# A change to a kernel

A Trainium2 kernel in Tile. Each change is traced through the code before it is run; then its result is given, and at the end why.

## The inputs

From the reference program:

~~~python
kernel_name = 'mk_recurrent_d1_jaxref_r4_d0d26a'
~~~

The reference program's inputs, by name, type and shape:

~~~text
L0_attn_x: float32 [16, 512, 256]
L0_attn_v_w: float32 [256, 256]
L0_attn_v_b: float32 [256]
L0_attn_out_w: float32 [256, 256]
L0_attn_out_b: float32 [256]
L0_attn_qmod_w: float32 [256, 16]
L0_attn_qmod_b: float32 [16]
L0_attn_kmod_w: float32 [256, 16]
L0_attn_kmod_b: float32 [16]
L0_attn_gate_w: float32 [256, 256]
L0_attn_gate_b: float32 [256]
L0_attn_mod_w: float32 [256, 128]
L0_attn_mod_b: float32 [128]
L0_attn_mod_basis: float32 [8, 16, 16]
L0_attn_freqs: float32 [16, 16, 8, 2]
L0_attn_amps: float32 [16, 16, 8]
L0_attn_phases: float32 [16, 16, 8]
L0_attn_cq_w: float32 [256, 128]
L0_attn_ck_w: float32 [256, 128]
L0_attn_ffn_w1: float32 [256, 1024]
L0_attn_ffn_b1: float32 [1024]
L0_attn_ffn_w2: float32 [1024, 256]
L0_attn_ffn_b2: float32 [256]
L0_attn_ln1_g: float32 [256]
L0_attn_ln1_b: float32 [256]
L0_attn_ln2_g: float32 [256]
L0_attn_ln2_b: float32 [256]
L0_ffn_w_gate: float32 [704, 256]
L0_ffn_w_up: float32 [704, 256]
L0_ffn_w_down: float32 [256, 704]
~~~

## The kernel

This version passes the check below.

~~~python
import math
from contextlib import ExitStack
import numpy as np
import concourse.bass as bass
import concourse.tile as tile
from concourse import mybir
from concourse.masks import make_identity
from concourse._compat import with_exitstack
F32 = mybir.dt.float32
I32 = mybir.dt.int32
F32R = mybir.dt.float32r
AF = mybir.ActivationFunctionType
ALU = mybir.AluOpType
AX = mybir.AxisListType
PSUM = bass.MemoryType.PSUM
DRAM = bass.MemoryType.DRAM
B, S, D = 16, 512, 256
H, M, W, R = 16, 16, 8, 8
HD = D // H
I_FF = 704
D_FF = 4 * D
ALPHA, MIX, STEP_A = 3.0, 0.15, 6.0
P = 128
NT = S // P
NC = D // P
CR = 8
SLOT = 32
VS = HD + 1
KS = 4 * CR + 4
KM = KS + 2
RV = 640
NEG = -1.0e30
LN_EPS = 1e-5
ROUND = 12582912.0
TURN = 6.283185
LEVEL = 6291456.0
EXPONENT = 0x7F800000
UNDER = 1.0 + 2.0**-22
@with_exitstack
def tile_block(ctx: ExitStack, tc: tile.TileContext, a: dict, pos: bass.AP, win: bass.AP, out: bass.AP):
    nc = tc.nc
    in_order = mybir.DependencyInfo(mybir.DependencyClass.NoSync, mybir.DependencyReason.DATA)
    class InOrder:
        def __init__(self, engine, fixed):
            self.engine, self.fixed, self.last = engine, fixed, None
        def follow(self, i):
            if self.fixed:
                if self.last is not None:
                    tc.add_manual_dep(i.ins, self.last.name, in_order, reason="order of an engine")
                self.last = i.ins
            return i
        def __getattr__(self, name):
            op = getattr(self.engine, name)
            return lambda *args, **kw: self.follow(op(*args, **kw))
    pe, dve = InOrder(nc.tensor, True), InOrder(nc.vector, False)
    def row_to_partitions(pool, src, n, name, eng=None):
        t = pool.tile([P, n], F32, name=name, tag=name)
        (eng or nc.sync).dma_start(out=t, in_=src.partition_broadcast(P))
        return t
    keep = ctx.enter_context(tc.tile_pool(name="keep", bufs=1))
    dram = ctx.enter_context(tc.tile_pool(name="scratch", bufs=1, space=DRAM))
    rstd = [keep.tile([P, NT], F32, name=f"rs{b}", tag=f"rs{b}") for b in range(B)]
    nmr = [keep.tile([P, NT], F32, name=f"nmr{b}", tag=f"nmr{b}") for b in range(B)]
    ident = keep.tile([P, P], F32, name="ident", tag="ident")
    make_identity(nc, ident)
    mhalf = keep.tile([P, NT], F32, name="mhalf", tag="mhalf")
    nc.gpsimd.memset(mhalf, -0.5)
    rv = dram.tile([B, H, RV], F32, name="rv", tag="rv")
    sb = ctx.enter_context(tc.tile_pool(name="sb", bufs=1))
    ps_m = ctx.enter_context(tc.tile_pool(name="ps_m", bufs=1, space=PSUM))
    ps_s = ctx.enter_context(tc.tile_pool(name="ps_s", bufs=1, space=PSUM))
    ps_c = ctx.enter_context(tc.tile_pool(name="ps_c", bufs=1, space=PSUM))
    ps = ctx.enter_context(tc.tile_pool(name="ps", bufs=3, space=PSUM))
    def load_x(b, t=None):
        if t is None:
            t = sb.tile([P, NT, D + 2], F32, name=f"x_{b}", tag="x", bufs=2)
        nc.sync.dma_start(out=t[:, :, :D], in_=a["x"][b].rearrange("(t p) d -> p t d", p=P))
        return t
    def statistics(mv, src):
        st = sb.tile([P, nc.vector.BN_STATS_DIM], F32, name="st", tag="st", bufs=2)
        dve.bn_stats(st, src)
        dve.bn_aggr(mv, st)
    def inverse_deviation(rs, var):
        nc.gpsimd.tensor_scalar(rs, var, LN_EPS, None, ALU.add)
        nc.gpsimd.tensor_tensor(rs, rs, mhalf[:, : rs.shape[1]], ALU.pow)
    def statistics_of(b, x):
        for t in range(NT):
            statistics(x[:, t, D : D + 2], x[:, t, :D])
        inverse_deviation(rstd[b], x[:, :, D + 1])
        nc.gpsimd.tensor_scalar(nmr[b], x[:, :, D], -1.0, None, ALU.mult)
        nc.gpsimd.tensor_tensor(nmr[b], nmr[b], rstd[b], ALU.mult)
    def layernorm(src, mean, rs, gain, bias):
        dve.scalar_tensor_tensor(src, src, mean, gain, ALU.subtract, ALU.mult)
        dve.scalar_tensor_tensor(src, src, rs, bias, ALU.mult, ALU.add)
    x_first = load_x(0)
    FR = 2 * 32 + H
    pos_sb = sb.tile([FR, S], F32, name="pos_sb", tag="ct0")
    fr = sb.tile([FR, M * W], F32, name="fr", tag="xqT")
    fr2 = sb.tile([H, M * W, 2], F32, name="fr2", tag="sl", bufs=2)
    dve.memset(pos_sb, 0.0)
    dve.memset(fr, 0.0)
    nc.sync.dma_start(out=fr2, in_=a["freqs"].rearrange("h m w c -> h (m w) c"))
    nc.sync.dma_start(out=fr[64:FR, :], in_=a["phases"].rearrange("h m w -> h (m w)"))
    for c in range(3):
        nc.sync.dma_start(out=pos_sb[32 * c : 32 * c + H, :], in_=pos[c].partition_broadcast(H))
    wq = keep.tile([P, NC, P], F32, name="wq", tag="wq")
    wk = keep.tile([P, NC, P], F32, name="wk", tag="wk")
    wm = keep.tile([P, NC, 64], F32, name="wm", tag="wm")
    m_bias = keep.tile([64, 1], F32, name="m_bias", tag="m_bias")
    wv = keep.tile([P, NC, D], F32, name="wv", tag="wv")
    wo = keep.tile([P, NC, D], F32, name="wo", tag="wo")
    nc.gpsimd.memset(wm, 0.0)
    nc.gpsimd.memset(m_bias, 0.0)
    for w, name in ((wq, "cq_w"), (wk, "ck_w")):
        nc.scalar.dma_start(out=w, in_=a[name].rearrange("(c p) n -> p c n", p=P))
    for at, name in ((0, "qmod"), (32, "kmod")):
        nc.scalar.dma_start(out=wm[:, :, at : at + H], in_=a[name + "_w"].rearrange("(c p) n -> p c n", p=P))
        nc.scalar.dma_start(out=m_bias[at : at + H, :], in_=a[name + "_b"].rearrange("(h o) -> h o", o=1))
    nc.scalar.dma_start(out=wv, in_=a["v_w"].rearrange("(c p) n -> p c n", p=P))
    NF = D_FF // P
    w1 = keep.tile([P, NC, D_FF], F32, name="w1", tag="w1")
    w2 = keep.tile([P, NF, D], F32, name="w2", tag="w2")
    fb1 = keep.tile([P, NF], F32, name="fb1", tag="fb1")
    sums = keep.tile([P, P], F32R, name="sums", tag="sums")
    rows = keep.tile([P, 3, D], F32R, name="rows", tag="rows")
    NI = (I_FF + P - 1) // P
    i_rows = [min(P, I_FF - i * P) for i in range(NI)]
    wgT = keep.tile([P, NC, I_FF], F32, name="wgT", tag="wgT")
    wuT = keep.tile([P, NC, I_FF], F32, name="wuT", tag="wuT")
    wdT = keep.tile([P, NI, D], F32, name="wdT", tag="wdT")
    v_aug = [keep.tile([P, NT, H, VS], F32, name=f"va{i}", tag=f"va{i}") for i in range(2)]
    def fp4_stages(dst, src, n, width):
        nb = width // 16
        widest = 2 * D if width <= 2 * D else I_FF
        def temporary(name, columns):
            return sb.tile([P, widest // columns], F32, name=f"{name}{widest}", tag=f"{name}{widest}")[
                :n, : width // columns
            ]
        amax, scale, inv = (temporary(x, 16) for x in ("amax", "scale", "inv"))
        def blocks(t):
            return t.rearrange("p (n k) -> p n k", k=16)
        def per_block(t):
            return t.unsqueeze(2).to_broadcast([n, nb, 16])
        dve.tensor_reduce(amax, blocks(src), AX.X, ALU.max, apply_absolute_value=True)
        dve.tensor_scalar(inv, amax, UNDER / 6.0, UNDER * 1e-12, ALU.mult, ALU.max)
        dve.reciprocal(inv, inv)
        nc.gpsimd.tensor_tensor(blocks(dst), blocks(src), per_block(inv), ALU.mult)
        nc.gpsimd.tensor_scalar(scale, amax, 1.0 / 6.0, 1e-12, ALU.mult, ALU.max)
        yield
        m = sb.tile([P, I_FF], F32, name="m", tag="m")[:n, :width]
        dve.tensor_scalar(m.bitcast(I32), dst.bitcast(I32), EXPONENT, None, ALU.bitwise_and)
        dve.tensor_scalar(m, m, 1.0, LEVEL, ALU.max, ALU.mult)
        yield
        dve.tensor_tensor(dst, dst, m, ALU.add)
        yield
        dve.tensor_tensor(dst, dst, m, ALU.subtract)
        nc.gpsimd.tensor_tensor(blocks(dst), blocks(dst), per_block(scale), ALU.mult)
    def fp4(dst, src, n, width):
        for _ in fp4_stages(dst, src, n, width):
            pass
    def bank(name):
        return ps.tile([P, 512], F32, name=name, tag="mm")
    mm = pe.matmul
    def turn(dst, src, one=ident):
        pe.transpose(dst, src, one)
    mask = sb.tile([P, S], F32, name="mask", tag="mask")
    nc.gpsimd.memset(mask, 0.0)
    nc.gpsimd.affine_select(
        out=mask[:, S - P :], in_=mask[:, S - P :], pattern=[[-1, P]], compare_op=ALU.is_ge, fill=NEG,
        base=P - 1, channel_multiplier=-1,
    )
    q_d = [dram.tile([H, KS, S], F32, name=f"q_d{i}", tag=f"q_d{i}") for i in range(2)]
    k_d = [dram.tile([H, KM, S], F32, name=f"k_d{i}", tag=f"k_d{i}") for i in range(2)]
    units = sb.tile([2 * H, S], F32, name="units", tag="junk")
    dve.memset(units, 1.0)
    own = 4 * CR
    for i in range(2):
        for image, at in ((q_d[i], own + 2), (k_d[i], own), (k_d[i], own + 4)):
            nc.sync.dma_start(out=image[:, at : at + 2, :], in_=units)
    cp = ps_c.tile([P, S], F32, name="cp", tag="cp")
    dve.memset(cp, 0.0)
    xns, vas, gates = {}, {}, {}
    later = []
    def caught_up():
        while later:
            later.pop(0)()
    SHARED = (((0, 0),), ((1, 0), (3, 384)), ((2, 0),))
    def biased(acc, i, lhs, rhs):
        mm(acc, sums, rows[:, i, :], start=True, stop=False)
        for c in range(len(lhs)):
            mm(acc, lhs[c], rhs[c], start=False, stop=(c == len(lhs) - 1))
    def project(b, x):
        xn = sb.tile([P, NT, D], F32, name=f"xn_{b}", tag="xn", bufs=3)
        xns[b] = xn
        for t in range(NT):
            nc.scalar.activation(
                xn[:, t, :], x[:, t, :D], AF.Identity, bias=nmr[b][:, t : t + 1], scale=rstd[b][:, t : t + 1]
            )
        xnT = sb.tile([P, NC, S], F32, name=f"xnT_{b}", tag="xnT")
        for c in range(NC):
            tp = bank(f"xtp_{b}_{c}")
            for t in range(NT):
                turn(tp[:, t * P : (t + 1) * P], xn[:, t, c * P : (c + 1) * P])
            if b == 0:
                nc.scalar.activation(xnT[:, c, :], tp, AF.Copy, accum_out=pooled_first[:, c : c + 1])
            else:
                nc.scalar.copy(xnT[:, c, :], tp)
            yield 0.43
        def halves(name, tag):
            return tuple(
                sb.tile([P, S], F32R, name=f"{name}_{half}_{b}", tag=t, bufs=n)
                for half, t, n in (("hi", "hi", 2), ("lo", tag, 1))
            )
        def split(acc, hi, lo, flip, scale, bias, places):
            step = slice(None, None, -1) if flip else slice(None)
            if bias is None:
                nc.scalar.activation(hi[:, step], acc, AF.Copy, scale=scale)
                op, by = ALU.mult, scale
            else:
                nc.scalar.activation(hi[:, step], acc, AF.Identity, bias=bias)
                op, by = ALU.add, bias
            def rest():
                dve.scalar_tensor_tensor(lo[:, step], acc, by, hi[:, step].bitcast(F32), op, ALU.subtract)
                for half, to in zip((hi, lo), places):
                    for place in to:
                        nc.sync.dma_start(out=place, in_=half.bitcast(F32))
            later.append(rest)
        def projected(w, n):
            acc = bank(f"qk_{b}_{w.name}")
            for c in range(NC):
                mm(acc[:n], w[:, c, :], xnT[:, c, :], start=(c == 0), stop=(c == NC - 1))
            return acc
        qi, ki = q_d[b % 2], k_d[b % 2]
        def content(image, *which):
            return [image[:, CR * i : CR * (i + 1), :] for i in which]
        acc = projected(wq, P)
        split(acc, *halves("q", "hT" if b > 1 else "lo"), True, MIX / math.sqrt(8.0), None, (content(qi, 0, 1), content(qi, 2, 3)))
        yield 1.71
        acc = projected(wk, P)
        split(acc, *halves("k", "lo"), False, 1.0, None, (content(ki, 0, 2), content(ki, 1, 3)))
        yield 1.71
        acc = projected(wm, 64)
        hi, lo = halves("m", "lo")
        for p0, image, at, flip in ((0, qi, own, True), (32, ki, own + 2, False)):
            part = slice(p0, p0 + H)
            split(acc[part], hi[part], lo[part], flip, 1.0, m_bias[part, :], [[image[:, at + i, :]] for i in range(2)])
        yield 1.71
        va = v_aug[b % 2]
        vas[b] = va
        for t in range(NT):
            vp = bank(f"vp_{b}_{t}")
            biased(
                vp[:, :D], 0, [xnT[:, c, t * P : (t + 1) * P] for c in range(NC)], [wv[:, c, :] for c in range(NC)]
            )
            nc.scalar.copy(va[:, t, :, 0:HD], vp[:, :D].rearrange("p (h d) -> p h d", d=HD))
            yield 0.96
    def operands(b, g):
        qs, ks = [], []
        for pair in range(2):
            qT = sb.tile([P, S], F32R, name=f"qT_{b}_{g}_{pair}", tag="qT", bufs=4)
            kT = sb.tile([P, S], F32R, name=f"kT_{b}_{g}_{pair}", tag="kT", bufs=4)
            for i in range(2):
                h = 4 * g + 2 * pair + i
                nc.sync.dma_start(out=qT[64 * i : 64 * i + KS, :].bitcast(F32), in_=q_d[b % 2][h])
                nc.sync.dma_start(out=kT[64 * i : 64 * i + KM, :].bitcast(F32), in_=k_d[b % 2][h])
            qs.append(qT)
            ks.append(kT)
        mx = sb.tile([P, 4, NT], F32, name=f"mx_{b}_{g}", tag="mx", bufs=2)
        return qs, ks, mx
    def maxima(b, g, ops, step, pair):
        qs, ks, mx = ops
        acc = ps_m.tile([P, 2, S], F32, name=f"ms_{b}_{g}_{pair}_{step}", tag="ms")
        for t, at in SHARED[step]:
            n = S - t * P
            for i in range(2):
                p0 = 64 * i
                mm(
                    acc[:, i, at : at + n],
                    qs[pair][p0 : p0 + KS, t * P : (t + 1) * P],
                    ks[pair][p0 : p0 + KS, :n],
                    start=True,
                    stop=True,
                    skip_group_check=True,
                )
        for t, at in SHARED[step]:
            n = S - t * P
            for i in range(2):
                junk = sb.tile([P, S], F32, name=f"junk_{b}_{g}_{pair}_{i}_{t}", tag="junk")
                dve.tensor_tensor_reduce(
                    junk[:, :n], acc[:, i, at : at + n], mask[:, S - n :], 1.0, -3.0e38, ALU.add, ALU.max,
                    mx[:, 2 * pair + i, t : t + 1],
                )
    def subtracted(b, g, ops):
        qs, ks, mx = ops
        n = 4 * NT
        mp = bank(f"mp_{b}_{g}")
        turn(mp[:n, :P], mx.rearrange("p h t -> p (h t)"))
        hi = sb.tile([n, P], F32R, name=f"mhi_{b}_{g}", tag="mhi")
        lo = sb.tile([n, P], F32R, name=f"mlo_{b}_{g}", tag="mlo")
        nc.scalar.activation(hi, mp[:n, :P], AF.Copy, scale=-1.0)
        dve.scalar_tensor_tensor(lo, mp[:n, :P], -1.0, hi.bitcast(F32), ALU.mult, ALU.subtract)
        for pair in range(2):
            for i, half in enumerate((hi, lo)):
                nc.sync.dma_start(
                    out=qs[pair][KS + i :: 64, :].bitcast(F32).rearrange("h (t p) -> h t p", p=P),
                    in_=half[2 * pair * NT : 2 * (pair + 1) * NT, :].bitcast(F32),
                )
    def table_of(b, g):
        table = sb.tile([P, 4, S], F32, name=f"table_{b}_{g}", tag="table", bufs=2)
        line = rv[b, 4 * g, :]
        nc.sync.dma_start(out=table, in_=bass.AP(line.tensor, line.offset, [[1, P], [RV, 4], [1, S]]))
        return table
    def weights(b, g, ops, table, where, step, pair):
        qs, ks, mx = ops
        width = sum(S - j * P for j, at in SHARED[step])
        if pair == 0:
            pr = sb.tile([P, 4, width], F32, name=f"pr_{b}_{g}_{step}", tag=f"pr{step}", bufs=2 if step == 0 else 1)
            for j, at in SHARED[step]:
                where[j] = pr[:, :, at : at + S - j * P]
            where[NT + step] = pr
        pr = where[NT + step]
        acc = ps_s.tile([P, 2, S], F32, name=f"ws_{b}_{g}_{pair}_{step}", tag="ws")
        for j, at in SHARED[step]:
            n = S - j * P
            for i in range(2):
                p0 = 64 * i
                mm(
                    acc[:, i, at : at + n],
                    ks[pair][p0 : p0 + KM, j * P : (j + 1) * P],
                    qs[pair][p0 : p0 + KM, :n],
                    start=True,
                    stop=True,
                    skip_group_check=True,
                )
        nc.scalar.activation(pr[:, 2 * pair : 2 * pair + 2, :], acc[:, :, :width], AF.Exp)
        mine = slice(2 * pair, 2 * pair + 2)
        for j, at in SHARED[step]:
            part = where[j][:, mine, :]
            nc.gpsimd.tensor_tensor(part, part, table[:, mine, j * P :], ALU.mult)
    def context(b, g, where):
        for j in range(NT):
            n = S - j * P
            for i in range(4):
                mm(
                    cp[SLOT * i : SLOT * i + VS, :n],
                    vas[b][:, j, 4 * g + i, :],
                    where[j][:, i, :],
                    start=(j == 0),
                    stop=(j == NT - 1),
                    skip_group_check=True,
                )
        ct = sb.tile([P, S], F32, name=f"ct_{b}_{g}", tag=f"ct{g}")
        nc.scalar.copy(ct[:, ::-1], cp)
        return ct
    def output(b, h, cts, half, mv):
        cTs = {}
        def normal(t):
            tp = bank(f"ctp_{b}_{t}").rearrange("p (h s) -> p h s", s=SLOT)
            for g in range(H // 4):
                turn(tp[:, 4 * g : 4 * g + 4, :].rearrange("p h s -> p (h s)"), cts[g][:, t * P : (t + 1) * P])
            rinv = sb.tile([P, H], F32, name=f"rinv_{b}_{t}", tag="rinv", bufs=2)
            dve.reciprocal(rinv, tp[:, :, HD])
            cx = sb.tile([P, H, HD], F32, name=f"cx_{b}_{t}", tag="cx", bufs=3)
            dve.tensor_tensor(cx, tp[:, :, 0:HD], rinv.unsqueeze(2).to_broadcast([P, H, HD]), ALU.mult)
            return cx.rearrange("p h d -> p (h d)")
        def turned(t, cx):
            t2 = bank(f"ct2_{b}_{t}")
            for c in range(NC):
                turn(t2[:, c * P : (c + 1) * P], cx[:, c * P : (c + 1) * P])
            cTs[t] = sb.tile([P, D], F32, name=f"cT_{b}_{t}", tag="cx", bufs=3)
            nc.scalar.copy(cTs[t], t2[:, :D])
        def product(t):
            op = bank(f"op_{b}_{t}")
            cT = cTs[t]
            biased(op[:, :D], 1, [cT[:, c * P : (c + 1) * P] for c in range(NC)], [wo[:, c, :] for c in range(NC)])
            later.append(lambda: add(t, op))
        def add(t, op):
            dve.tensor_tensor(h[:, t, :], op[:, :D], h[:, t, :], ALU.add)
            statistics(mv[:, t, :], h[:, t, :])
        first, second = 2 * half, 2 * half + 1
        cx = normal(first)
        yield 0.43
        cx2 = normal(second)
        yield 0.43
        turned(first, cx)
        yield 0.21
        turned(second, cx2)
        yield 0.21
        product(first)
        yield 0.96
        product(second)
        yield 0.96
    def normalised(b, h, half, mv):
        rs = sb.tile([P, 2], F32, name=f"rs1_{b}_{half}", tag="rs1")
        inverse_deviation(rs, mv[:, 2 * half : 2 * half + 2, 1])
        for i in range(2):
            t = 2 * half + i
            layernorm(h[:, t, :], mv[:, t, 0:1], rs[:, i : i + 1], g1, b1)
            yield
    def turned_h(b, h, half):
        hT = sb.tile([P, NC, 2 * P], F32, name=f"hT_{b}_{half}", tag="hT")
        tp = bank(f"htp_{b}_{half}")
        for c in range(NC):
            for t in range(2):
                turn(tp[:, (2 * c + t) * P : (2 * c + t + 1) * P], h[:, 2 * half + t, c * P : (c + 1) * P])
        nc.scalar.copy(hT.rearrange("p c t -> p (c t)"), tp)
        return hT
    def expand(b, half, hT):
        acts = []
        for f in range(NF):
            fp = bank(f"f1_{b}_{half}_{f}")
            for c in range(NC):
                mm(fp[:, : 2 * P], w1[:, c, f * P : (f + 1) * P], hT[:, c, :], start=(c == 0), stop=(c == NC - 1))
            act = sb.tile([P, 2 * P], F32, name=f"act_{b}_{half}_{f}", tag="act", bufs=NF + 2)
            nc.scalar.activation(act, fp[:, : 2 * P], AF.Gelu, bias=fb1[:, f : f + 1])
            acts.append(act)
        return acts
    def contract(b, h, half, acts, mv):
        def add(t, f2):
            dve.tensor_tensor(h[:, t, :], f2[:, :D], h[:, t, :], ALU.add)
            statistics(mv[:, t, :], h[:, t, :])
        for t in range(2 * half, 2 * half + 2):
            f2 = bank(f"f2_{b}_{t}")
            at = (t % 2) * P
            mm(f2[:, :D], sums, rows[:, 2, :], start=True, stop=False)
            for f in range(NF):
                mm(f2[:, :D], acts[f][:, at : at + P], w2[:, f, :], start=False, stop=(f == NF - 1))
                if f % 2:
                    yield 0.88
            later.append(lambda t=t, f2=f2: add(t, f2))
    def finish(b, h, half, mv, gated):
        rs = sb.tile([P, 2], F32, name=f"rs2_{b}_{half}", tag="rs2")
        inverse_deviation(rs, mv[:, 2 * half : 2 * half + 2, 1])
        for i in range(2):
            t = 2 * half + i
            layernorm(h[:, t, :], mv[:, t, 0:1], rs[:, i : i + 1], g2, b2)
            xr = sb.tile([P, D], F32, name=f"xr_{b}_{t}", tag="xr", bufs=1)
            nc.sync.dma_start(out=xr, in_=a["x"][b, t * P : (t + 1) * P, :])
            gt = gated[:, t, :]
            nc.gpsimd.tensor_tensor(gt, gt, h[:, t, :], ALU.mult)
            nc.gpsimd.tensor_tensor(gt, gt, xr, ALU.add)
            nc.sync.dma_start(out=out[b, t * P : (t + 1) * P, :], in_=gt)
            yield
    HI = I_FF // 2
    def quantised(b, t, count):
        xq = sb.tile([P, 2, D], F32, name=f"xq_{b}_{t}", tag="xq", bufs=2)
        src = xns[b][:, t : t + count, :].rearrange("p t d -> p (t d)")
        return xq, fp4_stages(xq.rearrange("p t d -> p (t d)")[:, : count * D], src, P, count * D)
    def turned_x(b, t, xq):
        xq = xq[:, t % 2, :]
        tp = bank(f"xqtp_{b}_{t}")
        for c in range(NC):
            turn(tp[:, c * P : (c + 1) * P], xq[:, c * P : (c + 1) * P])
        xqT = sb.tile([P, D], F32, name=f"xqT_{b}_{t}", tag="xqT")
        nc.scalar.copy(xqT, tp[:, :D])
        return xqT
    def hidden(b, t, xqT):
        hid = sb.tile([P, I_FF], F32, name=f"hid_{b}_{t}", tag="hid", bufs=2)
        def halves():
            for s in range(2):
                cut = slice(s * HI, (s + 1) * HI)
                if s == 1:
                    both = ps_s.tile([P, 2, S], F32, name=f"gu_{b}_{t}", tag="ws")
                    gp, up = both[:, 0, :], both[:, 1, :]
                else:
                    gp, up = bank(f"gp_{b}_{t}"), bank(f"up_{b}_{t}")
                for wT, acc in ((wgT, gp), (wuT, up)):
                    for c in range(NC):
                        mm(
                            acc[:, :HI],
                            xqT[:, c * P : (c + 1) * P],
                            wT[:, c, cut],
                            start=(c == 0),
                            stop=(c == NC - 1),
                        )
                sl = sb.tile([P, HI], F32, name=f"sl_{b}_{t}_{s}", tag="sl", bufs=2)
                nc.scalar.activation(sl, gp[:, :HI], AF.Silu)
                dve.tensor_tensor(hid[:, cut], up[:, :HI], sl, ALU.mult)
                yield
        return hid, halves(), fp4_stages(hid, hid, P, I_FF)
    def turned_hidden(b, t, hq):
        hqT = sb.tile([P, NI, P], F32, name=f"hqT_{b}_{t}", tag="hqT")
        for first, count in ((0, 4), (4, 2)):
            tp = bank(f"hqtp_{b}_{t}_{first}")
            for i in range(count):
                n = i_rows[first + i]
                turn(tp[:n, i * P : (i + 1) * P], hq[:, (first + i) * P : (first + i) * P + n])
            full = sum(i_rows[first + i] == P for i in range(count))
            nc.scalar.copy(hqT[:, first : first + full, :].rearrange("p i t -> p (i t)"), tp[:, : full * P])
            if full < count:
                n = i_rows[first + full]
                nc.scalar.copy(hqT[:n, first + full, :], tp[:n, full * P : (full + 1) * P])
        return hqT
    def gate(b, t, hqT):
        dp = bank(f"dp_{b}_{t}")
        for i in range(NI):
            n = i_rows[i]
            mm(dp[:, :D], hqT[:n, i, :], wdT[:n, i, :], start=(i == 0), stop=(i == NI - 1))
        nc.scalar.activation(gates[b][:, t, :], dp[:, :D], AF.Silu)
    class Work:
        def __init__(self, pieces):
            self.pieces, self.left = pieces, 0.0
        def spend(self, budget):
            self.left += budget
            while self.left > 0.0:
                cost = next(self.pieces, None)
                if cost is None:
                    break
                self.left -= cost
    def take(pieces, count):
        for _ in range(count):
            yield next(pieces)
    amps_rows = sb.tile([H, M * W], F32, name="amps_rows", tag="mhi")
    nc.scalar.dma_start(out=amps_rows, in_=a["amps"].rearrange("h m w -> h (m w)"))
    def early(n, name):
        return sb.tile([P, D], F32, name=name, tag="act", bufs=NF + 2)[:n]
    gw = [early(P, f"gw{c}") for c in range(NC)]
    mw = early(P, "mw").rearrange("p (c n) -> p c n", c=NC)
    gb = early(B, "gb")
    mb = sb.tile([P, 1], F32, name="mb", tag="mb")
    basis = sb.tile([P, M], F32, name="basis", tag="basis")
    window = sb.tile([P, S], F32, name="window", tag="hT")
    zeros = sb.tile([P, 2, RV - S], F32, name="zeros", tag="mlo")
    for c in range(NC):
        nc.scalar.dma_start(out=gw[c], in_=a["gate_w"][c * P : (c + 1) * P, :])
    nc.scalar.dma_start(out=mw, in_=a["mod_w"].rearrange("(c p) n -> p c n", p=P))
    plain = sb.tile([1, 3, D], F32, name="plain", tag="pr1")
    low = sb.tile([1, 3, D], F32R, name="low", tag="hqT")
    for i, name in enumerate(("v_b", "out_b", "ffn_b2")):
        nc.scalar.dma_start(out=plain[:, i, :], in_=a[name].rearrange("(o n) -> o n", o=1))
    dve.memset(rows.bitcast(F32), 0.0)
    dve.memset(sums.bitcast(F32), 1.0)
    statistics_of(0, x_first)
    nc.scalar.copy(rows[0:1], plain)
    dve.tensor_tensor(low, plain, rows[0:1].bitcast(F32), ALU.subtract)
    nc.sync.dma_start(out=rows[1:2].bitcast(F32), in_=low.bitcast(F32))
    for t in v_aug:
        nc.gpsimd.memset(t, 1.0)
    pooled_first = sb.tile([P, NC], F32, name="pooled_first", tag="pooled_first")
    x_second = load_x(1)
    def raw_weights(name, parts):
        t = sb.tile([P, I_FF], F32, name=name, tag="hid", bufs=2)
        for to, cut, src in parts:
            nc.sync.dma_start(out=t[to, cut], in_=src)
        return t
    every = slice(0, P)
    def gate_and_up_weights():
        last, half = 5 * P, I_FF - 5 * P
        both = ((a["w_gate"], wgT), (a["w_up"], wuT))
        turning = None
        for i in range(6):
            if i < 4:
                (src, wT), first = both[i % 2], i // 2 * 2
                parts = [(every, slice(k * D, (k + 1) * D), src[(first + k) * P : (first + k + 1) * P, :]) for k in range(2)]
                places = [(wT[:, :, first * P : (first + 2) * P], 0, 2 * P)]
            elif i == 4:
                parts = [(every, slice(k * D, (k + 1) * D), both[k][0][last - P : last, :]) for k in range(2)]
                places = [(both[k][1][:, :, last - P : last], k * P, P) for k in range(2)]
            else:
                parts = [(slice(k * half, (k + 1) * half), slice(0, D), both[k][0][last:, :]) for k in range(2)]
                places = [(both[k][1][:, :, last:], k * half, half) for k in range(2)]
            width = D if i == 5 else 2 * D
            raw = raw_weights(f"raw_{i}", parts)
            fp4(raw[:, :width], raw[:, :width], P, width)
            if turning is not None:
                turn_weights(*turning)
            turning = (i, raw, width, places)
            yield 0.43
        turn_weights(*turning)
        yield 0.2
    def turn_weights(i, raw, width, places):
        tp = bank(f"wtp_{i}")
        rows_ = width // NC
        for k in range(width // D):
            for c in range(NC):
                turn(tp[:, c * rows_ + k * P : c * rows_ + (k + 1) * P], raw[:, k * D + c * P : k * D + (c + 1) * P])
        for to, at, n in places:
            nc.scalar.copy(to, tp[:, :width].rearrange("p (c n) -> p c n", c=NC)[:, :, at : at + n])
    gate_and_up = gate_and_up_weights()
    next(gate_and_up)
    beginning = project(0, x_first)
    for _ in take(beginning, 5):
        caught_up()
    ops = operands(0, 0)
    def banded(name, free, pattern, base, width):
        t = sb.tile([P] + free, F32, name=name, tag=name)
        nc.gpsimd.memset(t, 1.0)
        nc.gpsimd.affine_select(
            out=t, in_=t, pattern=pattern, compare_op=ALU.is_ge, fill=0.0, base=base, channel_multiplier=1
        )
        nc.gpsimd.affine_select(
            out=t, in_=t, pattern=[[-k, n] for k, n in pattern], compare_op=ALU.is_ge, fill=0.0,
            base=width - 1 - base, channel_multiplier=-1,
        )
        return t
    of_head = banded("of_head", [H // 2], [[-M, H // 2]], 0, M)
    of_mod = banded("of_mod", [H], [[-R, H]], 0, R)
    of_gate = banded("of_gate", [2, 2 * M], [[M * W, 2], [-W, 2 * M]], 0, W)
    nc.gpsimd.dma_start(out=gb, in_=a["gate_b"].partition_broadcast(B))
    nc.gpsimd.dma_start(out=mb, in_=a["mod_b"].rearrange("(p o) -> p o", o=1))
    for r in range(R):
        nc.gpsimd.dma_start(out=basis[r::R, :], in_=a["mod_basis"][r])
    nc.gpsimd.dma_start(out=window, in_=win.partition_broadcast(P))
    nc.gpsimd.memset(zeros, 0.0)
    nc.gpsimd.dma_start(
        out=rv.rearrange("b h u -> (b h) u").rearrange("(p n) u -> p n u", n=2)[:, :, S:RV], in_=zeros
    )
    own_rows = sb.tile([FR, H], F32, name="own_rows", tag="mdT")
    dve.memset(own_rows, 0.0)
    for c in range(3):
        at = slice(32 * c, 32 * c + H)
        nc.scalar.copy(own_rows[at, :], ident[at, at])
        if c < 2:
            nc.scalar.copy(fr[at, :], fr2[:, :, c])
    nc.scalar.activation(pos_sb, pos_sb, AF.Copy, scale=1.0 / (2.0 * math.pi))
    frs = sb.tile([FR, H, M * W], F32, name="frs", tag="pr0", bufs=2)
    dve.tensor_tensor(
        frs, fr.unsqueeze(1).to_broadcast([FR, H, M * W]), own_rows.unsqueeze(2).to_broadcast([FR, H, M * W]), ALU.mult
    )
    ap = bank("amps_ps")
    turn(ap[:, :H], amps_rows, ident[:H, :H])
    amp = sb.tile([P, H, 2 * M], F32, name="amp", tag="junk")
    dve.tensor_tensor(
        amp.rearrange("p (k e) q -> p k e q", e=2),
        ap[:, :H].rearrange("p (k e) -> p k e", e=2).unsqueeze(3).to_broadcast([P, H // 2, 2, 2 * M]),
        of_gate.unsqueeze(1).to_broadcast([P, H // 2, 2, 2 * M]),
        ALU.mult,
    )
    mod = early(P, "mod").rearrange("p (h m) -> p h m", m=M)
    dve.tensor_tensor(
        mod, basis.unsqueeze(1).to_broadcast([P, H, M]), of_mod.unsqueeze(2).to_broadcast([P, H, M]), ALU.mult
    )
    def gate_tables(first, n, pT):
        md = bank(f"md_{first}")
        for c in range(NC):
            mm(md[:, :n], mw[:, c, :], pT[:, c, :], start=(c == 0), stop=(c == NC - 1))
        yield 0.5
        mdT = sb.tile([P, B], F32, name=f"mdT_{first}", tag="mdT")
        dve.tensor_scalar(mdT[:, :n], md[:, :n], mb, None, ALU.add)
        gp = bank(f"gl_{first}")
        for c in range(NC):
            mm(gp[:n, : H * M], pT[:, c, :], gw[c], start=(c == 0), stop=False)
        mm(gp[:n, : H * M], mdT[:, :n], mod.rearrange("p h m -> p (h m)"), start=False, stop=True)
        flat = early(n, f"gl_{first}")
        gl = flat.rearrange("b (h m) -> b h m", m=M)
        dve.tensor_tensor(flat, gp[:n, : H * M], gb[:n], ALU.add)
        mx = sb.tile([B, H], F32, name=f"gmx_{first}", tag="gmx")[:n]
        dve.tensor_reduce(mx, gl, AX.X, ALU.max)
        dve.tensor_tensor(gl, gl, mx.unsqueeze(2).to_broadcast([n, H, M]), ALU.subtract)
        nc.scalar.activation(gl, gl, AF.Exp)
        sm = sb.tile([B, H], F32, name=f"gsm_{first}", tag="gsm")[:n]
        dve.tensor_reduce(sm, gl, AX.X, ALU.add)
        dve.reciprocal(sm, sm)
        dve.tensor_tensor(gl, gl, sm.unsqueeze(2).to_broadcast([n, H, M]), ALU.mult)
        yield 0.6
        gT = bank(f"gT_{first}")
        for c in range(2):
            turn(gT[:, c * B : c * B + n], flat[:, c * P : (c + 1) * P], ident[:n, :n])
        yield 0.2
        own = early(P, f"own_{first}").rearrange("p (c n) -> p c n", c=2)
        dens = sb.tile([P, 2, S], F32, name=f"dens_{first}", tag="table", bufs=2)
        rows_ = H // 2 * n
        for c in range(2):
            mine = own[:, c, :rows_]
            dve.tensor_tensor(
                mine.rearrange("p (h b) -> p h b", b=n),
                gT[:, c * B : c * B + n].unsqueeze(1).to_broadcast([P, H // 2, n]),
                of_head.unsqueeze(2).to_broadcast([P, H // 2, n]),
                ALU.mult,
            )
            kn = bank(f"kern_{first}_{c}")
            mm(kn[:rows_], mine, kernels[:, c, :], start=True, stop=True)
            nc.scalar.activation(dens[:rows_, c, :], kn[:rows_], AF.Sigmoid, scale=STEP_A)
            dve.scalar_tensor_tensor(
                dens[:rows_, c, :], dens[:rows_, c, :], ALPHA, window[:rows_], ALU.mult, ALU.mult
            )
        nc.scalar.activation(dens[:rows_], dens[:rows_], AF.Exp)
        for c in range(2):
            nc.sync.dma_start(
                out=rv[first : first + n, c * H // 2 : (c + 1) * H // 2, 0:S].rearrange("b h u -> h b u"),
                in_=dens[:rows_, c, :],
            )
    pT_first = sb.tile([P, NC, 1], F32, name="pT_first", tag="pT_first")
    dve.tensor_scalar(pT_first[:, :, 0], pooled_first, 1.0 / S, None, ALU.mult)
    kernels = sb.tile([P, 2, S], F32, name="kernels", tag="gated", bufs=2)
    tables = gate_tables(0, 1, pT_first)
    next(gate_and_up)
    kps = [bank(f"kernels_ps{c}") for c in range(2)]
    rests = {}
    for k in range(H // 2 + 1):
        if k < H // 2:
            pool, tag = ((ps_m, "ms"), (ps_s, "ws"))[k % 2]
            arg = pool.tile([P, 2, S], F32, name=f"arg{k}", tag=tag)
            for e in range(2):
                mm(arg[:, e, :], frs[:, 2 * k + e, :], pos_sb, start=True, stop=True)
            rests[k] = sb.tile([P, 2, S], F32, name=f"rest{k}", tag="table", bufs=2)
            dve.tensor_scalar(rests[k], arg, ROUND, None, ALU.add)
            dve.scalar_tensor_tensor(rests[k], rests[k], -ROUND, arg, ALU.add, ALU.subtract)
        if k in (1, 3, 5):
            next(tables)
        if k in (2, 4, 6, 8):
            next(gate_and_up)
        if k > 0:
            k -= 1
            tag, bufs = (("pr1", 1), ("gated", 2))[k % 2]
            sines = sb.tile([P, 2, S], F32, name=f"sines{k}", tag=tag, bufs=bufs)
            nc.scalar.activation(sines, rests[k], AF.Sin, scale=-TURN)
            acc, row = kps[k // 4], 2 * M * (k % 4)
            for e in range(2):
                mm(
                    acc[row : row + 2 * M, :], amp[:, 2 * k + e, :], sines[:, e, :],
                    start=(e == 0), stop=(e == 1), skip_group_check=True,
                )
            if k % 4 == 3:
                nc.scalar.copy(kernels[:, k // 4, :], acc)
    for _ in tables:
        pass
    for i in range(6):
        maxima(0, 0, ops, i // 2, i % 2)
        next(beginning, None)
    subtracted(0, 0, ops)
    xq, stages = quantised(0, 0, 2)
    for _ in stages:
        pass
    def down_weights():
        for c in range(NC):
            raw = raw_weights(f"raw_d{c}", [(every, slice(0, I_FF), a["w_down"][c * P : (c + 1) * P, :])])
            for _ in fp4_stages(raw, raw, P, I_FF):
                yield 0.3
            yield 0.3
            for first, count in ((0, 4), (4, 2)):
                tp = bank(f"wtp_d{c}_{first}")
                for i in range(count):
                    n = i_rows[first + i]
                    turn(tp[:n, i * P : (i + 1) * P], raw[:, (first + i) * P : (first + i) * P + n])
                full = sum(i_rows[first + i] == P for i in range(count))
                cols = slice(c * P, (c + 1) * P)
                nc.scalar.copy(
                    wdT[:, first : first + full, cols], tp[:, : full * P].rearrange("p (i n) -> p i n", n=P)
                )
                if full < count:
                    n = i_rows[first + full]
                    nc.scalar.copy(wdT[:n, first + full, cols], tp[:n, full * P : (full + 1) * P])
            yield 1.3
    nc.scalar.dma_start(out=fb1, in_=a["ffn_b1"].rearrange("(c p) -> p c", p=P))
    g1 = row_to_partitions(keep, a["ln1_g"], D, "g1")
    b1 = row_to_partitions(keep, a["ln1_b"], D, "b1")
    g2 = row_to_partitions(keep, a["ln2_g"], D, "g2")
    b2 = row_to_partitions(keep, a["ln2_b"], D, "b2")
    nc.sync.dma_start(out=wo, in_=a["out_w"].rearrange("(c p) n -> p c n", p=P))
    pooled = early(B - 1, "pooled")
    seconds, spread = {}, {}
    def read(b):
        statistics_of(b, seconds[b])
        spread[b] = sb.tile([P, NT, B - 1], F32, name=f"spread_{b}", tag="spread", bufs=6)
        nc.gpsimd.memset(spread[b], 0.0)
        nc.gpsimd.tensor_copy(spread[b][:, :, b - 1], rstd[b])
    def pool_of(b):
        acc = bank(f"pooled_{b}")[: B - 1]
        for t in range(NT):
            mm(acc[:, : D + 1], spread[b][:, t, :], seconds[b][:, t, : D + 1], start=(t == 0), stop=(t == NT - 1))
        shift = sb.tile([B, 1], F32, name=f"shift_{b}", tag="shift")[: B - 1]
        nc.scalar.copy(shift, acc[:, D : D + 1])
        if b == 1:
            dve.tensor_scalar(pooled, acc[:, :D], shift, None, ALU.subtract)
        else:
            dve.scalar_tensor_tensor(pooled, acc[:, :D], shift, pooled, ALU.subtract, ALU.add)
    def load_ahead(b):
        place = None
        if b % 4 > 1:
            place = (w1, w2)[b % 2].rearrange("p c n -> p (c n)")[:, : NT * (D + 2)]
            place = place.rearrange("p (t d) -> p t d", t=NT)
        seconds[b] = load_x(b, place)
    def means(first, last):
        for b in range(first, last + 1):
            if b + 2 < B:
                read(b + 2)
            pool_of(b)
            if b + 4 < B:
                load_ahead(b + 4)
            yield 1.8
    def gates_of_rest():
        tp = bank("pooled_tp")
        for c in range(NC):
            turn(tp[:, c * B : c * B + B - 1], pooled[:, c * P : (c + 1) * P], ident[: B - 1, : B - 1])
        pT = sb.tile([P, NC, B - 1], F32, name="pT", tag="pT")
        nc.scalar.activation(
            pT, tp[:, : NC * B].rearrange("p (c b) -> p c b", b=B)[:, :, : B - 1], AF.Copy, scale=1.0 / S
        )
        yield from gate_tables(1, B - 1, pT)
    seconds[1] = x_second
    read(1)
    for b in (2, 3, 4):
        load_ahead(b)
    read(2)
    STEPS = 4 * B
    BURSTS = 6
    waiting, hq, cts, turned_hs, acts, coming, mv = None, None, [], {}, {}, None, None
    xqs = {0: xq}
    stages = iter(())
    dve.fixed = True
    for s in range(STEPS + NT):
        b, g = divmod(s, H // 4)
        old = b - 1
        attends, has_old = s < STEPS, b > 0
        following = divmod(s + 1, H // 4) if s + 1 < STEPS else None
        if waiting is not None:
            cts.append(context(*waiting))
            waiting = None
        def pieces():
            nonlocal coming, mv
            if g == 0:
                if b + 1 < B:
                    coming = project(b + 1, x_second if b == 0 else load_x(b + 1))
                    yield from take(coming, 2)
                if has_old:
                    mv = sb.tile([P, NT, 2], F32, name=f"mv1_{old}", tag="mv1")
                    leaving = output(old, xns[old], cts[:4], 0, mv)
                    yield from take(leaving, 1)
                    if b + 1 < B:
                        yield from take(coming, 1)
                    yield from take(leaving, 2)
                    if b + 1 < B:
                        yield from take(coming, 1)
                    yield from leaving
                    if not attends:
                        yield from output(old, xns[old], cts[:4], 1, mv)
                else:
                    yield from gate_and_up
                    yield from take(coming, 2)
                    yield from down_weights()
            elif g == 1:
                if has_old and attends:
                    leaving = output(old, xns[old], cts[:4], 1, mv)
                    yield from take(leaving, 1)
                    if b + 1 < B:
                        yield from take(coming, 1)
                    yield from take(leaving, 2)
                    if b + 1 < B:
                        yield from take(coming, 1)
                    yield from leaving
                if b + 1 < B:
                    yield from take(coming, 1 if has_old else 3)
                if has_old:
                    turned_hs[0] = turned_h(old, xns[old], 0)
                    yield 0.43
                else:
                    yield from means(1, 5)
            elif has_old:
                if g == 2:
                    mv = sb.tile([P, NT, 2], F32, name=f"mv2_{old}", tag="mv2")
                    if b + 1 < B:
                        yield from coming
                yield from contract(old, xns[old], g - 2, acts[g - 2], mv)
                if g == 2:
                    turned_hs[1] = turned_h(old, xns[old], 1)
                    yield 0.43
            else:
                if g == 2:
                    yield from coming
                yield from means(5 * g - 4, 5 * g)
                if g == 3:
                    yield from gates_of_rest()
        if attends and g == 0:
            gates[b] = sb.tile([P, NT, D], F32, name=f"gated_{b}", tag="gated", bufs=2)
        work = Work(pieces())
        budget = (7.5, 7.3, 9.5, 7.1)[g] / BURSTS
        if attends:
            table, where = table_of(b, g), {}
            if following:
                ahead = operands(*following)
            for i in range(BURSTS):
                if following:
                    maxima(*following, ahead, i // 2, i % 2)
                weights(b, g, ops, table, where, i // 2, i % 2)
                next(stages, None)
                caught_up()
                work.spend(budget)
            waiting = (b, g, where)
        for _ in stages:
            pass
        for _ in work.pieces:
            caught_up()
        caught_up()
        if s == NT - 1:
            for w, name in ((w1, "ffn_w1"), (w2, "ffn_w2")):
                nc.sync.dma_start(out=w, in_=a[name].rearrange("(c p) n -> p c n", p=P))
        if has_old and (g == 1 or not attends):
            cts = cts[4:]
        if attends:
            xqT = turned_x(b, g, xqs[s // 2])
        if hq is not None:
            hqT = turned_hidden(*before, hq)
        if following:
            subtracted(*following, ahead)
        norms = iter(())
        if has_old:
            if g < 2:
                norms = (
                    _ for half in ((g,) if attends else (0, 1) if g == 0 else ()) for _ in normalised(old, xns[old], half, mv)
                )
            else:
                norms = finish(old, xns[old], g - 2, mv, gates[old])
        gating = (before, hqT) if hq is not None else None
        hq = None
        if attends:
            hq, halves, stages = hidden(b, g, xqT)
            before = (b, g)
            ops = ahead
            next(halves)
            next(norms, None)
            next(norms, None)
            next(halves)
        if gating:
            gate(*gating[0], gating[1])
        if has_old and g in (1, 2):
            acts[g - 1] = expand(old, g - 1, turned_hs[g - 1])
        next(stages, None)
        for _ in norms:
            pass
        pair = {1: (b, 2), 2: (b + 1, 0)}.get(g)
        if pair and pair[0] < B:
            xqs[(4 * pair[0] + pair[1]) // 2], more = quantised(*pair, 2)
            next(more)
            stages = (_ for run in (stages, more) for _ in run)
        if g in (1, 2) or not attends:
            for _ in stages:
                pass
_ATTN = [
    "x", "v_w", "v_b", "out_w", "out_b", "qmod_w", "qmod_b", "kmod_w", "kmod_b", "gate_w", "gate_b",
    "mod_w", "mod_b", "mod_basis", "freqs", "amps", "phases", "cq_w", "ck_w", "ffn_w1", "ffn_b1",
    "ffn_w2", "ffn_b2", "ln1_g", "ln1_b", "ln2_g", "ln2_b",
]
_INS = {f"L0_attn_{n}": n for n in _ATTN} | {f"L0_ffn_{n}": n for n in ("w_gate", "w_up", "w_down")}
def _shape_constants():
    d = np.arange(S - 1, -1, -1).astype(np.float32)
    p1 = d / np.float32(S)
    p2 = np.sign(d) * np.sqrt(d + np.float32(1e-6)) / np.float32(math.sqrt(S))
    pos = np.stack([p1, p2, np.ones_like(d)]).astype(np.float32)
    win = np.exp(-(d**2) / np.float32(2.0 * (S / 4.0) ** 2)).astype(np.float32)
    return pos, win
def kernel(**inputs):
    import concourse.bacc as _bacc
    from concourse.bass_utils import run_bass_kernel_spmd as _run
    nc = _bacc.Bacc("TRN2", target_bir_lowering=False, num_devices=1)
    arrays, args = {}, {}
    def add(name, value):
        value = np.ascontiguousarray(value)
        arrays[f"in_{name}_dram"] = value
        return nc.dram_tensor(
            f"in_{name}_dram", value.shape, mybir.dt.from_np(value.dtype), kind="ExternalInput"
        ).ap()
    for name, short in _INS.items():
        args[short] = add(name, inputs[name])
    pos, win = (add(n, v) for n, v in zip(("pos", "win"), _shape_constants()))
    out = nc.dram_tensor("out_0_dram", (B, S, D), F32, kind="ExternalOutput").ap()
    with tile.TileContext(nc) as tc:
        tile_block(tc, args, pos, win, out)
    r = _run(nc, [arrays], core_ids=[0])
    return r.results[0]["out_0_dram"]
~~~

## The check

Each version is built for the chip and then run in the instruction-level simulator with its race detector on. The run must end, and the outputs must be finite and agree with the reference within bounds. A version can fail by a data race, a semaphore race, a deadlock, NaN or inf, wrong values, a read of memory that it has not written, or a refusal by the build. The simulator fills memory that was never written with NaN and refuses most reads of bytes that still belong to an earlier tile. Tile gives a tile its slot at its first write; tiles of one tag take their slots in the order in which the code first writes them, while other ready work may be reordered; a deadlock over slots is found when the kernel is built. The race detector takes semaphore waits and drains, with what follows from them, as order. Queue order serves between TensorE's matmuls and transposes, except in the row-tile case below; on another engine it does not order a compute instruction's write after an earlier compute instruction's read, whatever the distance. It also counts as data races, when nothing orders them, two engines on one PSUM bank and 32-partition quadrant, reads included; two matmuls from different row tiles of one tiling mode into one bank and quadrant; and two Pool instructions in which different Q7 cores both read or both write the same 16 partitions, the cores being counted from each operand's start partition. A wait on an engine's compute instruction covers its earlier compute instructions. Most reads of SBUF or PSUM bytes last written under another tensor's name are refused, padding included.

## Change 1, to the kernel above

~~~diff
--- before.py
+++ after.py
@@ -429,11 +429,11 @@
                     yield 0.88
             later.append(lambda t=t, f2=f2: add(t, f2))
     def finish(b, h, half, mv, gated):
-        rs = sb.tile([P, 2], F32, name=f"rs2_{b}_{half}", tag="rs2")
-        inverse_deviation(rs, mv[:, 2 * half : 2 * half + 2, 1])
         for i in range(2):
             t = 2 * half + i
-            layernorm(h[:, t, :], mv[:, t, 0:1], rs[:, i : i + 1], g2, b2)
+            rs = sb.tile([P, 1], F32, name=f"rs2_{b}_{t}", tag="rs2", bufs=2)
+            inverse_deviation(rs, mv[:, t, 1:2])
+            layernorm(h[:, t, :], mv[:, t, 0:1], rs, g2, b2)
             xr = sb.tile([P, D], F32, name=f"xr_{b}_{t}", tag="xr", bufs=1)
             nc.sync.dma_start(out=xr, in_=a["x"][b, t * P : (t + 1) * P, :])
             gt = gated[:, t, :]
@@ -807,8 +807,9 @@
         if waiting is not None:
             cts.append(context(*waiting))
             waiting = None
+        down = None
         def pieces():
-            nonlocal coming, mv
+            nonlocal coming, mv, down
             if g == 0:
                 if b + 1 < B:
                     coming = project(b + 1, x_second if b == 0 else load_x(b + 1))
@@ -816,12 +817,6 @@
                 if has_old:
                     mv = sb.tile([P, NT, 2], F32, name=f"mv1_{old}", tag="mv1")
                     leaving = output(old, xns[old], cts[:4], 0, mv)
-                    yield from take(leaving, 1)
-                    if b + 1 < B:
-                        yield from take(coming, 1)
-                    yield from take(leaving, 2)
-                    if b + 1 < B:
-                        yield from take(coming, 1)
                     yield from leaving
                     if not attends:
                         yield from output(old, xns[old], cts[:4], 1, mv)
@@ -851,7 +846,8 @@
                     mv = sb.tile([P, NT, 2], F32, name=f"mv2_{old}", tag="mv2")
                     if b + 1 < B:
                         yield from coming
-                yield from contract(old, xns[old], g - 2, acts[g - 2], mv)
+                down = contract(old, xns[old], g - 2, acts[g - 2], mv)
+                yield from take(down, NF // 2) if g == 3 and attends else down
                 if g == 2:
                     turned_hs[1] = turned_h(old, xns[old], 1)
                     yield 0.43
@@ -864,7 +860,7 @@
         if attends and g == 0:
             gates[b] = sb.tile([P, NT, D], F32, name=f"gated_{b}", tag="gated", bufs=2)
         work = Work(pieces())
-        budget = (7.5, 7.3, 9.5, 7.1)[g] / BURSTS
+        budget = (4.1 if has_old else 7.5, 6.4, 10.0, 3.6 if has_old else 7.1)[g] / BURSTS
         if attends:
             table, where = table_of(b, g), {}
             if following:
@@ -873,12 +869,9 @@
                 if following:
                     maxima(*following, ahead, i // 2, i % 2)
                 weights(b, g, ops, table, where, i // 2, i % 2)
-                next(stages, None)
                 caught_up()
                 work.spend(budget)
             waiting = (b, g, where)
-        for _ in stages:
-            pass
         for _ in work.pieces:
             caught_up()
         caught_up()
@@ -908,24 +901,36 @@
             before = (b, g)
             ops = ahead
             next(halves)
-            next(norms, None)
-            next(norms, None)
+            if g != 3:
+                next(norms, None)
+                next(norms, None)
             next(halves)
+            next(stages)
+            if has_old and g == 0 and b + 1 < B:
+                for _ in take(coming, 2):
+                    caught_up()
+                caught_up()
+            if has_old and g == 3:
+                next(norms)
+                for _ in down:
+                    pass
+                caught_up()
         if gating:
             gate(*gating[0], gating[1])
         if has_old and g in (1, 2):
             acts[g - 1] = expand(old, g - 1, turned_hs[g - 1])
-        next(stages, None)
-        for _ in norms:
-            pass
+        if not attends:
+            for _ in norms:
+                pass
         pair = {1: (b, 2), 2: (b + 1, 0)}.get(g)
         if pair and pair[0] < B:
             xqs[(4 * pair[0] + pair[1]) // 2], more = quantised(*pair, 2)
             next(more)
             stages = (_ for run in (stages, more) for _ in run)
-        if g in (1, 2) or not attends:
-            for _ in stages:
-                pass
+        for _ in stages:
+            pass
+        for _ in norms:
+            pass
 _ATTN = [
     "x", "v_w", "v_b", "out_w", "out_b", "qmod_w", "qmod_b", "kmod_w", "kmod_b", "gate_w", "gate_b",
     "mod_w", "mod_b", "mod_basis", "freqs", "amps", "phases", "cq_w", "ck_w", "ffn_w1", "ffn_b1",
~~~

### Trace

1. The hunks, in the diff's order.
   - `finish`: tag `rs2` changes from one [P, 2] tile per half to a [P, 1] tile per `t`, with `bufs=2`. `inverse_deviation` now reads `mv[:, t, 1:2]` inside the loop.
   - `down = None` is set each step and made nonlocal in `pieces`.
   - `pieces`, g == 0: two `take(coming, 1)` calls are removed from between the pieces of `output`.
   - `pieces`, g >= 2: `contract` is held in `down`. For g == 3 with attention only `take(down, NF // 2)` is consumed.
   - Budgets change. `next(stages, None)` leaves the burst loop, and the drain after it goes.
   - After the second `next(halves)` come `next(stages)`, at g == 0 two pieces of `coming`, and at g == 3 `next(norms)`, the rest of `down`, then `caught_up()`.
   - Norms and stages are drained at the end of each step. Tags touched include `rs2`, `mv2`, `mm` (PSUM, 3 banks), `hi`, `lo`, `hT` and `m`.

2. Operands of the new `finish`. `rs` is [P, 1], so `mhalf[:, : rs.shape[1]]` is [P, 1], and `mv[:, t, 1:2]` is [P, 1]. Both Pool instructions are on SBUF with partition start 0. The second reads what the first wrote, on the same partitions and so the same Q7 core. `layernorm` takes `rs` as a pointer scalar, which is a legal shape. Two slots for tiles of 4 bytes per partition are no space concern.

3. Count of `coming`. `project` yields 2 (transposes) + 3 (q, k, m) + 4 (v) = 9. Old split for b >= 1: four at g == 0, three at g == 1, and the rest at g == 2. New split at g == 0: `take(coming, 2)` in `pieces`, then `take(coming, 2)` after the halves, again four. Then g == 1 takes three and g == 2 the last two. The q and k splits append `rest` to `later`; each is run by `caught_up()` inside the new loop. The images `q_d[(b+1) % 2]` are read by `operands(b+1, 0)` at g == 3, three steps later in the code. That order survives.

4. Stages. `hidden` returns `fp4_stages(hid, hid, P, I_FF)`, and `next(stages)` comes after both halves have written `hid`. At g == 1 and g == 2 the chained generator runs the rest of `hid` first, then the rest of `more`. `for _ in stages: pass` finishes both before the next step, and so before `turned_hidden(*before, hq)` and `turned_x` read them. With nothing left over for the next step, dropping the burst-loop advance loses no stage. When `attends` is false, `stages` is the exhausted iterator, so its drain is empty.

5. How far does `take(down, NF // 2)` run `contract`? `NF = 1024 // 128 = 8`, so the count is 4. For half = 1 the loop is `for t in range(2, 4)`. With t = 2:
   - first `next`: bank `f2_0_2`, the bias matmul, f = 0, f = 1, yield;
   - second: f = 2, 3, yield;
   - third: f = 4, 5, yield;
   - fourth: f = 6, 7, and `if f % 2: yield 0.88` suspends at f = 7.

   The line `later.append(lambda t=t, f2=f2: add(t, f2))` stands after the f loop, so it needs a fifth `next`. `take` is `for _ in range(count): yield next(pieces)`; asked for a fifth value it ends without resuming `contract`. After `for _ in work.pieces: caught_up()` and the following `caught_up()`, all eight products of t = 2 have been issued, but `add(2, f2)` has never entered `later`.

6. What does the first such step do next? It is s = 7: b = 1, g = 3, old = 0. `norms = finish(0, xns[0], 1, mv, gates[0])`, with `mv` the tile `mv2_0` made at s = 6. Then:
   - `next(halves)`, `next(halves)`, `next(stages)`;
   - `next(norms)`, which runs `finish` for i = 0, t = 2: `inverse_deviation(rs, mv[:, 2, 1:2])`, then `layernorm(h[:, 2, :], mv[:, 2, 0:1], rs, g2, b2)`, the gate product and the output DMA;
   - only then `for _ in down: pass`, whose first resume appends `add(2, f2)`.

   Who writes `mv2_0[:, 2, :]` before that read? The only writer is `statistics(mv[:, t, :], h[:, t, :])` in the `add` of `contract`. At s = 6 (half 0) it wrote t = 0 and 1. The writes for t = 2 and 3 come after `next(norms)`. `mv1_0` is another tile under another tag, so its statistics do not supply these bytes.

7. Could Tile move the write ahead of the read? It derives dependencies from the traced order, so a read traced before the write becomes a write-after-read and not a wait for the value. The in-order chain on `dve` also places `layernorm` ahead of `add`. Nothing repairs the order. On `mv2_0`, the first tile of tag `mv2`, the bytes read are unwritten. For old = 1 and later, the single slot of `mv2` holds the earlier tile's statistics under another name.

8. Is there a slot cycle over `mm` at build? `f2_0_2` holds one of three banks until `add(2)`. In between, `mp`, `xqtp`, `hqtp` (two), `gp` and `up` are allocated. The remaining two banks serve them in turn: at most `gp` and `up` are live together, and their readers are traced before `add(2)`. `f2_0_3` takes a bank whose readers are already traced. With slots taken from the free pool there is no cycle.

9. Other places. `act` has 10 slots; `acts[1]` is held to the end of `down` at g == 3, and no `expand` runs at g == 3. With `attends` false, `pieces` consumes all of `down`, so the tail steps keep the right order. `hi` (two slots), `hT` (q) and `lo` (k) at the moved q and k pieces are drained piece by piece.

10. Weighing. One fault stands, certain on every schedule: at s = 7 the Pool `tensor_scalar` with `LN_EPS` reads `mv2_0[:, 2, 1]` before any instruction has written it, because `take` leaves `contract` suspended at the f = 7 yield, ahead of `later.append`. NaN in token tile 2 of batch 0 would be the consequence, and wrong layernorm order lies behind that. The read of unwritten bytes comes first, so the forecast is a failure by a read of unwritten memory, with NaN as the nearest alternative naming.

Verdict before the run: it reads memory that it has not written, or goes out of bounds (chance of passing: 3 in 100).

### Result

The version read memory that it had not written, or went out of bounds.

~~~text
RuntimeError: Attempt to read data for sbuf tensor mv2_0_2718 (id: 586) accessed memory that's uninitialized
~~~

## Trying a fix

Steps 5 and 6 of the trace found this fault: `mv2_0_2718` is the tile `mv2_0`, read through `mv[:, 2, 1:2]` at s = 7. A repair can queue `add(2, f2)` within the four pieces that `take` consumes; queuing it ahead of the f = 7 yield also leaves bank `f2_0_3` unopened.

~~~diff
--- before.py
+++ after.py
@@ -426,7 +426,8 @@
             for f in range(NF):
                 mm(f2[:, :D], acts[f][:, at : at + P], w2[:, f, :], start=False, stop=(f == NF - 1))
+                if f == NF - 1:
+                    later.append(lambda t=t, f2=f2: add(t, f2))
                 if f % 2:
                     yield 0.88
-            later.append(lambda t=t, f2=f2: add(t, f2))
     def finish(b, h, half, mv, gated):
         for i in range(2):
~~~

The fourth piece now issues the last product of t = 2 and queues its `add`, and `caught_up()` runs it before `next(norms)`. The rest of `down` then does the same for t = 3 before the second norm. The `mm` bank of t = 2 is released earlier, so slot pressure falls. The remaining risk is a second fault in the moved `coming` pieces or norms that this one hid; their counts and slots recount clean, so passing is likely. Chance of passing: 88 in 100.

The patched version passed the check.

The run confirms the cure: `add(t, f2)` is queued before the last yield of each t, so the draining that the change already had reaches it before `finish`. The patched version was not run on a chip. The patch writes no explicit wait and keeps the split of `down`. Because `add(2, f2)` is now traced before `finish` reads its results, Tile derives from that order the wait that the reads need. Another place to mend would be the count, with `take(down, NF // 2 + 1)`, at the price of opening `f2_0_3` before the halves; no run tested that.

## Why change 1 failed

The deciding rule comes from the code: a generator runs nothing past its last consumed yield, and work that it would have queued there does not exist for the code traced next.

In the passing kernel the append also followed the f loop, but draining `work.pieces` ran each `contract` to its end before the `finish` of the same half.

A chip would be harmed: the traced order normalises tile 2 before the FFN product is added, using bytes that hold no statistics of it.

The trace in hindsight. The forecast was right, and by the real cause. Steps 5 and 6 decided it, and they hold. The message names the tile and not the instruction: besides the Pool read of `mv[:, 2, 1:2]`, the first instruction of `layernorm` reads `mv[:, 2, 0:1]`, which is unwritten for the same reason, so the message does not tell which of the two reads was refused. Recounted: 9 pieces in `project`, split 4, 3, 2; s = 7 gives b = 1, g = 3. Step 8's bank argument leaned on how slots are freed, and step 7's remark on later batches was not reached in the failing version. The failing version got through the build and into the simulator, which settles step 8 for this check: there is no slot deadlock. The patched version traces `add(2, f2)` earlier and so does not test that case; its pass settles the doubts of steps 3, 4 and 9 for this check. The wrong layernorm order named in step 10 has the same cause, and the patch removes it too.

To carry over. When a generator is cut short with a fixed number of `next` calls, check which statements lie after the last consumed yield, and whether deferred work queued there produces something that the code traced next will read.
